# A change to a kernel

A Trainium2 kernel in raw Bass. Each change is traced through the code before it is run; then its result is given, and at the end why.

## The inputs

From the reference program:

~~~python
kernel_name = 'mk_xattn_ffn_d4_seqx_r8_9b6396'
~~~

The reference program's inputs, by name, type and shape:

~~~text
x: float32 [16, 128, 256]
ctx_512: float32 [16, 128, 64]
L0_xattn_Wc: float32 [256, 256]
L0_xattn_bc: float32 [256]
L0_ffn_router_w: float32 [2048, 256]
L0_ffn_router_b: float32 [2048]
L0_ffn_expert_w: float32 [8, 256, 256]
L0_ffn_expert_b: float32 [8, 256]
L1_xattn_Wq: float32 [2048, 256]
L1_xattn_w_kc_q: float32 [16, 128, 192]
L1_xattn_w_kc_kv: float32 [16, 128, 64]
L1_xattn_W_qr: float32 [16, 192, 64]
L1_xattn_W_kr: float32 [16, 64, 64]
L1_xattn_Wo: float32 [256, 2048]
L1_ffn_w_gate: float32 [704, 256]
L1_ffn_w_up: float32 [704, 256]
L1_ffn_w_down: float32 [256, 704]
L1_ffn_up_reorder_index: int32 [256]
L1_ffn_down_reorder_index: int32 [704]
L2_xattn_Wq: float32 [2048, 256]
L2_xattn_w_kc_q: float32 [16, 128, 192]
L2_xattn_w_kc_kv: float32 [16, 128, 64]
L2_xattn_W_qr: float32 [16, 192, 64]
L2_xattn_W_kr: float32 [16, 64, 64]
L2_xattn_Wo: float32 [256, 2048]
L2_ffn_gate_w: float32 [16, 256]
L2_ffn_u: float32 [1024, 256]
L2_ffn_g: float32 [1024, 256]
L2_ffn_d: float32 [256, 1024]
L3_xattn_Wq: float32 [256, 256]
L3_xattn_Wkv_expand: float32 [512, 64]
L3_xattn_Wout: float32 [256, 256]
L3_ffn_gate_w: float32 [256, 16]
L3_ffn_expert_bias: float32 [16]
L3_ffn_shared_gate_w: float32 [256, 128]
L3_ffn_shared_up_w: float32 [256, 128]
L3_ffn_shared_down_w: float32 [128, 256]
L3_ffn_experts_gate_up: float32 [16, 256, 256]
L3_ffn_experts_down: float32 [16, 128, 256]
~~~

## The kernel

This version passes the check below. Parts that the changes do not touch are left out, as marked.

~~~python
from contextlib import ExitStack
import numpy as np
import concourse.bass as bass
from concourse import mybir
F32 = mybir.dt.float32
BF16 = mybir.dt.bfloat16
I32 = mybir.dt.int32
ALU = mybir.AluOpType
ACT = mybir.ActivationFunctionType
AX = mybir.AxisListType
P = 128
TILES = 16
D = 256
KC = D // P
H = 16
DC = 64
# ... lines 17 to 84 left out
def first(i):
    return type(i) is int and i == 0
def last(i, ahead):
    return type(i) is int and i + ahead >= TILES
def row(t, i):
    return t[:, bass.ds(i, 1), :].rearrange("p a n -> p (a n)")
def cols(ap, n):
    return ap.rearrange("p (k a) -> p k a", a=1).to_broadcast([ap.shape[0], ap.shape[1], n])
def build(nc, ins, out, stop=99):
    ctx = ExitStack()
    with ctx:
        def sb(name, shape, dt=F32):
            return ctx.enter_context(nc.sbuf_tensor(name, shape, dt))
        scope, owned = [ctx], []
        def sems(prefix, names):
            made = {n: scope[-1].enter_context(nc.semaphore(prefix + "_" + n)) for n in names.split()}
            owned.extend(made.values())
            return made
        cat, cn = const_layout()
# ... lines 104 to 120 stand in the diff
        RS = sb("RS", [P, TILES])
        st6 = sb("st6", [P, 6])
        mv = sb("mv", [P, 2])
        vr = sb("vr", [P, 1])
        mhalf = sb("mhalf", [P, 1])
# ... lines 126 to 131 stand in the diff
        ps = ctx.enter_context(nc.psum_tensor("ps", [P, 8, 512], F32))
        def const(name, rows=P):
            o, w = cat[name]
            return C[0:rows, o:o + w]
        ident, ones, pair = const("ident"), const("ones"), const("pair")
        G = sems("g", "consts x ctx out half wl kv kvt kvs b w bs b3 one3")
# ... lines 138 to 140 left out
            def take(self, n, rows=P):
                a = arena[0:rows, self.at:self.at + n]
                self.at += n
                assert self.at <= ARN, self.at
                return a
        LN_STEPS = 1
        def norm_dve(dve, st, S, i, turned="xT"):
# ... lines 148 to 150 left out
            dve.sem_inc(S["seen"], 1)
            dve.bn_aggr(mv[:, :], st6[:, :]).then_inc(S["mv"], 1)
            dve.wait_ge(S["mv"], i + 1)
            dve.tensor_scalar(vr[:, :], mv[:, 1:2], EPS, None, ALU.add).then_inc(S["var"], 1)
            dve.wait_ge(S["rstd"], i + 1)
            if not first(i):
                dve.wait_ge(S[turned], i)
            dve.tensor_scalar(xn[:, :], xt, mv[:, 0:1], rstd[:, 0:1], ALU.subtract, ALU.mult).then_inc(S["xn"], 1)
        def norm_pool(pool, S, i):
            pool.wait_ge(S["var"], i + 1)
            pool.tensor_tensor(rstd[:, :], vr[:, :], mhalf[:, :], ALU.pow).then_inc(S["rstd"], 1)
        def norm_pe(pe, S, i):
            pe.wait_ge(S["xn"], i + 1)
            for c in range(KC):
                t = pe.transpose(ps[:, 4, c * P:(c + 1) * P], xn[:, c * P:(c + 1) * P], ident)
            t.then_inc(S["xT"], 1)
# ... lines 167 to 174 stand in the diff
                dve.tensor_reduce(mx[:, 4 * b:4 * b + 4], sc, AX.X, ALU.max).then_inc(S["mx"], 1)
# ... lines 176 to 194 stand in the diff
        def exp_act(act, S, i, scale, b):
            act.wait_ge(S["sub"], 4 * i + (b + 1))
            act.activation(prb[:, 4 * b:4 * b + 4, :], prb[:, 4 * b:4 * b + 4, :], ACT.Exp, scale=scale).then_inc(S["exp"], 1)
# ... lines 198 to 247 stand in the diff
            norm_dve(dve, None, S, 0)
            front(0)
            after(0)
            softmax_dve(dve, S, 0)
            norm_dve(dve, None, S, 1)
            front(1)
            with dve.Fori(0, LAST - 1) as i:
# ... lines 255 to 309 stand in the diff
                    early(i)
            norm_pe(pe, S, 0)
            begin(0)
            front(0)
            scores(0)
            norm_pe(pe, S, 1)
            begin(1)
            front(1)
            with pe.Fori(0, LAST - 1) as i:
# ... lines 319 to 331 stand in the diff
            kr = A.take(TILES * 2 * DC).rearrange("p (t n) -> p t n", t=TILES)
            t1 = A.take(TILES * DC).rearrange("p (t n) -> p t n", t=TILES)
            @block.sync
            def _(sp):
                sp.dma_start(C[:, :], ins["consts"]).then_inc(G["consts"], 16)
                sp.dma_start(CTX[:, :, :], ins["ctx"]).then_inc(G["ctx"], 16)
                sp.dma_start(X[:, :, :], ins["x"]).then_inc(G["x"], 16)
# ... lines 339 to 347 stand in the diff
                dve.wait_ge(G["consts"], 16)
                dve.wait_ge(G["ctx"], 16)
                hc = DC // 2
                def tab(name, a, b):
                    return const(name)[:, a:b].rearrange("p (a n) -> p a n", a=1).to_broadcast([P, TILES, b - a])
                st(dve.tensor_tensor(t1[:, :, 0:hc], CTX[:, :, hc:DC], tab("sink", 0, hc), ALU.mult))
                st(dve.tensor_tensor(t1[:, :, hc:DC], CTX[:, :, 0:hc], tab("sink", hc, DC), ALU.mult))
# ... lines 355 to 361 stand in the diff
                for q in range(4):
                    for k in range(4):
                        t = pe.transpose(ps[:, q, k * P:(k + 1) * P], kr[:, 4 * q + k, :], ident)
                    t.then_inc(G["kvt"], 1)
            @block.scalar
            def _(act):
                for q in range(4):
                    act.wait_ge(G["kvt"], q + 1)
# ... lines 370 to 376 stand in the diff
        parts = A.take(3 * N0 // P).bitcast(BF16).rearrange("p (k m n) -> p k m n", k=3, m=2)
        b3 = A.take(N0, 3).bitcast(BF16)
        ones3 = A.take(P // 2, 3).bitcast(BF16)
        AFTER_F0 = A.at
        def load_f0(sp):
            for m, n in enumerate(("b0r", "b0e")):
                sp.dma_start(b16[:, m, :], ins[n].rearrange("a (p n) -> (a p) n", p=P)).then_inc(G["b"], 16)
            for n, t in (("w0r", rw), ("w0e", ew)):
                sp.dma_start(t, ins[n]).then_inc(G["w"], 16)
            sp.wait_ge(G["bs"], 6)
            for k in range(3):
                for m in range(2):
                    sp.dma_start(b3[k:k + 1, m * N0:(m + 1) * N0].rearrange("a (p n) -> a p n", p=P),
                                 parts[:, k, m, :]).then_inc(G["b3"], 16)
        def split_bias(pool):
            st = Steps(pool, G["bs"])
            pool.memset(ones3, 1.0).then_inc(G["one3"], 1)
            pool.wait_ge(G["b"], 32)
# ... lines 395 to 397 left out
            pool.wait_ge(G["one3"], 1)
        def layer0_attn():
            S = sems("a0", NORM + " " + TAIL + " w kd pl vc seen2 xb")
            A = Arena()
# ... lines 402 to 408 stand in the diff
                def _(sp):
                    sp.dma_start(rep, ins["ctx_rep"]).then_inc(S["w"], 16)
                    sp.dma_start(wc, ins["w0c"]).then_inc(S["w"], 16)
                    sp.dma_start(bc, ins["b0c"]).then_inc(S["w"], 16)
                    load_f0(sp)
                @block.gpsimd
# ... lines 415 to 423 stand in the diff
                    def front(i):
# ... lines 425 to 436 stand in the diff
                    def keys(i):
# ... lines 438 to 444 stand in the diff
                    def scores(i):
                        pe.wait_ge(S["xnT"], i + 1)
# ... lines 447 to 463 stand in the diff
            def experts(n):
                return A.take(n * D).rearrange("p (e o) -> p e o", e=n)
            xTs = [xnT[:, :, :], A.take(KC * P).rearrange("p (c s) -> p c s", c=KC)]
            L = [b[:, :, :].rearrange("p h t -> p (h t)").rearrange("p (e o) -> p e o", e=E0) for b in (prb, prT)]
# ... lines 468 to 470 left out
            assert A0.at <= AFTER_A0
# ... lines 472 to 485 left out
            with nc.Block() as block:
                @block.gpsimd
                def _(pool):
                    def body(i, u):
# ... lines 490 to 494 left out
                        pool.sem_inc(S["pl"], 1)
                        pool.tensor_tensor(EX[u], L[u], bc(hi1, E0), ALU.subtract).then_inc(S["sub"], 1)
                        pool.wait_ge(S["ex"], i + 1)
                        pool.sem_inc(S["pl"], 1)
                        pool.tensor_tensor(df, df, ones[:, 0:1].to_broadcast([P, D]), ALU.add).then_inc(S["ex1"], 1)
                        pool.wait_ge(S["mask"], i + 1)
                        pool.wait_ge(S["exps"], i + 1)
                        pool.sem_inc(S["pl"], 1)
# ... lines 503 to 507 left out
                def _(pe):
                    pe.wait_ge(G["w"], 32)
                    pe.wait_ge(G["b3"], 96)
                    pe.wait_ge(G["one3"], 1)
# ... lines 512 to 526 left out
                    def logits(i, u):
                        pe.wait_ge(S["xnT"], i + 1)
                        def free(q):
                            if q and not first(i):
                                pe.wait_ge(S["lgs"], 4 * i + (q - 3))
                        maps(i, u, rw, 0, 0, free, S["lg"])
                    def outputs(i, u):
                        def free(q):
                            if not first(i):
                                pe.wait_ge(S["fin"], E0 * i + (2 * q + 2 - E0))
# ... lines 537 to 548 left out
                def _(act):
                    def columns(i, u):
                        act.wait_ge(S["xT"], i + 1)
                        act.activation(xTs[u], ps[:, 0, 0:KC * P].rearrange("p (c s) -> p c s", c=KC), ACT.Copy).then_inc(S["xnT"], 1)
                    def keep(i, u, q):
                        act.wait_ge(S["lg"], 4 * i + (q + 1))
                        if q == 0 and not (type(i) is int and i < 2):
                            act.wait_ge(S["me"], i - 1)
                            act.sem_inc(S["seen"], 1)
                        act.activation(L[u][:, 2 * q:2 * q + 2, :], ps[:, q, :].rearrange("p (e o) -> p e o", e=2), ACT.Copy).then_inc(S["lgs"], 1)
                    def body(i, u):
# ... lines 560 to 564 left out
                        act.wait_ge(S["sub"], i + 1)
# ... lines 566 to 577 left out
                def _(dve):
                    net = Steps(dve, S["net"], 9)
                    fin = Steps(dve, S["fin"], E0)
                    def norm(i):
# ... lines 582 to 584 left out
                        dve.sem_inc(S["seen"], 1)
                        dve.bn_aggr(mv[:, :], st6[:, :]).then_inc(S["mv"], 1)
                        dve.wait_ge(S["mv"], i + 1)
                        dve.tensor_scalar(vr[:, :], mv[:, 1:2], EPS, None, ALU.add).then_inc(S["var"], 1)
                    def normalise(i):
# ... lines 590 to 592 left out
                        dve.tensor_scalar(xn[:, :], row(X, i), mv[:, 0:1], rstd[:, 0:1], ALU.subtract, ALU.mult).then_inc(S["xn"], 1)
                    def two_largest(i, u):
# ... lines 595 to 604 left out
                        if not first(i):
                            dve.wait_ge(S["sub"], i)
# ... lines 607 to 629 left out
                    def body(i, u):
# ... lines 631 to 639 left out
                        dve.reciprocal(wt, df).then_inc(S["wt"], 1)
# ... lines 641 to 648 left out
        def latent_attn(layer):
            S = sems(f"a{layer}", NORM + " " + TAIL + " wr wv wkq wq f fs r rTs kc vc ql qp qs seen2")
            rot = layer == 2
            A = Arena()
            bf = A.take(8 * D)
            af = A.take(KC * H * 2 * HQ if rot else KC * H * DC)
            dm = A.take(2 * H * DC, HQ).rearrange("p (c h d) -> p c h d", c=2, h=H)
            keep = A.at
            wq = A.take(H * D).rearrange("p (h n) -> p h n", h=H)
            if rot:
                kq = A.take(H * 2 * HQ).rearrange("p (h q) -> p h q", h=H)
            else:
                kq = A.take(2 * H * P, HQ).rearrange("p (c h k) -> p c h k", c=2, h=H)
            wo = A.take(H * D).rearrange("p (h n) -> p h n", h=H)
            kv = A.take(H * DC).rearrange("p (h d) -> p h d", h=H)
# ... lines 664 to 670 stand in the diff
                def _(sp):
                    n = str(layer)
                    sp.dma_start(qr[0], ins[f"w{n}qr"][:, 0:8 * 2 * HQ]).then_inc(S["wr"], 16)
                    sp.dma_start(qr[1], ins[f"w{n}qr"][:, 8 * 2 * HQ:]).then_inc(S["wr"], 16)
                    sp.dma_start(kr, ins[f"w{n}kr"]).then_inc(S["wr"], 16)
                    sp.dma_start(kv, ins[f"w{n}kv"]).then_inc(S["wv"], 16)
                    sp.dma_start(wo, ins[f"w{n}o"]).then_inc(S["wv"], 16)
# ... lines 678 to 680 left out
                def _(pe):
                    pe.wait_ge(S["wr"], 48)
                    for c in range(2):
                        for h in range(H):
                            q = qr[h // 8].rearrange("p (h q) -> p h q", h=8)[:, h % 8, c * HQ:(c + 1) * HQ]
                            t = pe.matmul(ps[0:HQ, 2 * c + h // 8, (h % 8) * DC:(h % 8 + 1) * DC], q, kr[:, h, :], start=True, stop=True)
# ... lines 687 to 714 left out
                def _(act):
                    act.wait_ge(S["f"], 1)
                    act.activation(dm, ps[0:HQ, 0:4, :].rearrange("p (c b) (h d) -> p c (b h) d", c=2, d=DC), ACT.Copy).then_inc(S["fs"], 1)
                    act.wait_ge(S["f"], 2)
                    act.activation(bf.rearrange("p (b n) -> p b n", b=4), ps[:, 4:8, :], ACT.Copy).then_inc(S["fs"], 1)
                    if not rot:
                        act.wait_ge(S["f"], 3)
                        act.activation(mh, ps[:, 0:2, :].rearrange("p b (h d) -> p (b h) d", d=DC), ACT.Copy).then_inc(S["fs"], 1)
                        act.wait_ge(S["f"], 4)
                        act.activation(af.rearrange("p (b n) -> p b n", b=4), ps[:, 4:8, :], ACT.Copy).then_inc(S["fs"], 1)
                    else:
                        for q in range(KC * H // 2):
                            act.wait_ge(S["f"], 3 + q)
                            act.activation(af[:, q * 4 * HQ:(q + 1) * 4 * HQ], ps[:, q % 8, 0:4 * HQ], ACT.Copy).then_inc(S["fs"], 1)
# ... lines 729 to 731 left out
            G8 = H // 2
            with nc.Block() as block:
                @block.gpsimd
                def _(pool):
                    def front(i):
                        if not first(i):
                            pool.wait_ge(S["sc"], 4 * i)
                        pool.sem_inc(S["seen2"], 1)
                        pool.tensor_copy(kcur[:, 0:P], row(KVT, i)).then_inc(S["kc"], 1)
                        if rot:
                            for g in range(G8):
                                if g >= 2:
                                    pool.wait_ge(S["r"], G8 * i + (g - 1))
# ... lines 745 to 754 stand in the diff
                        if rot:
                            for g in range(G8):
                                q = ps[0:HQ, 4 + g % 2, :].rearrange("p (f k s) -> p f k s", f=2, k=2)
                                dve.wait_ge(S["ql"], G8 * i + (g + 1))
                                if g >= 2:
                                    dve.wait_ge(S["qs"], 2 * G8 * i + (2 * g - 2))
                                for f in range(2):
                                    dve.tensor_tensor(qc[:, g % 2, f, :, :], q[:, f, :, :], tab("cosq", f), ALU.mult)
                                    dve.tensor_tensor(qs[:, g % 2, 1 - f, :, :], q[:, 1 - f, :, :], tab("sinq", 1 - f), ALU.mult).then_inc(S["qp"], 1)
# ... lines 764 to 777 stand in the diff
                        if g >= 2:
                            pe.wait_ge(S["qp"], 2 * G8 * i + (2 * g - 2))
                        for f in range(2):
                            for k in range(2):
                                for c in range(KC):
                                    o = (c * H + 2 * g + k) * 2 * HQ + f * HQ
                                    t = pe.matmul(ps[0:HQ, 4 + g % 2, (2 * f + k) * P:(2 * f + k + 1) * P], af[:, o:o + HQ], xnT[:, c, :], start=(c == 0), stop=(c == KC - 1))
                        t.then_inc(S["ql"], 1)
                    def rotated(i, g):
                        for f in range(2):
                            pe.wait_ge(S["qs"], 2 * G8 * i + (2 * g + f + 1))
                            for k in range(2):
                                t = pe.matmul(ps[DC * k:DC * k + DC, 6 + g // 4, (g % 4) * P:(g % 4 + 1) * P], dm[:, f, 2 * g + k, :],
# ... lines 791 to 795 left out
                    def front(i):
                        if rot:
                            for g in range(1, G8):
                                queries(i, g)
                                rotated(i, g - 1)
                            rotated(i, G8 - 1)
                        else:
                            pe.wait_ge(S["xnT"], i + 1)
                            for q in range(2):
                                for k in range(4):
                                    for c in range(KC):
                                        m = 4 * q + k
                                        t = pe.matmul(ps[:, 5 + q, k * P:(k + 1) * P], af[:, c * 1024 + m * P:c * 1024 + (m + 1) * P], xnT[:, c, :],
                                                      start=(c == 0), stop=(c == KC - 1))
                                t.then_inc(S["r"], 1)
                    def scores(i):
# ... lines 812 to 830 stand in the diff
            A = Arena()
# ... lines 832 to 853 left out
            with nc.Block() as block:
# ... lines 855 to 859 left out
                def _(pool):
                    pool.wait_ge(S["idx"], 16)
                    for n, src in (("g", "w1gate"), ("u", "w1up")):
                        for c in range(FC1):
                            pool.indirect_dma_start(nat[n][:, c, :], None, ins[src], bass.IndirectOffsetOnAxis(ap=idx[:, c:c + 1], axis=0)).then_inc(S["ga"], 16)
# ... lines 865 to 913 left out
                def _(act):
                    for k, n in enumerate("dgu"):
# ... lines 916 to 918 left out
                        act.activation(ws[n], flat[:, 0:w], ACT.Copy).then_inc(S["bcs"], 1)
                        act.wait_ge(S["qT"], k + 1)
                        if n == "d":
                            act.activation(qT["d"][:, 0:FC1 - 1, :], psb[:, 0:(FC1 - 1) * D].rearrange("p (c n) -> p c n", n=D), ACT.Copy)
                            act.activation(qT["d"][0:FL1, FC1 - 1, :], psb[0:FL1, (FC1 - 1) * D:FC1 * D], ACT.Copy).then_inc(S["qTs"], 1)
                        else:
                            act.activation(qT[n], psb[:, 0:2048].rearrange("p (c n) -> p c n", c=2)[:, :, 0:FF1], ACT.Copy).then_inc(S["qTs"], 1)
                    act.wait_ge(S["qTs"], 3)
            with nc.Block() as block:
# ... lines 928 to 932 left out
                def _(dve):
# ... lines 934 to 960 left out
                    def result(i):
# ... lines 962 to 965 left out
                        dve.tensor_tensor(row(X, i), row(X, i), V[:, 0:D], ALU.add).then_inc(S["xo"], 1)
                        dve.wait_ge(S["xo"], i + 1)
                    def step(i):
                        gate_up(i)
                        if not first(i):
                            result(i - 1)
                        if not last(i, 1):
                            rows_in(i + 1)
                        hidden(i)
# ... lines 975 to 1087 left out
        def top_two(dve, st, Z, s1, s2, w, m1, m2, top):
            first = const("first").rearrange("p (a e) -> p a e", a=1).to_broadcast([P, TILES, E2])
# ... lines 1090 to 1099 left out
        def layer2_ffn():
            S = sems("f2", "seen bn mv var rstd xn xT xnT dve w xt lg lgs ex vt vts cnt gs q qs vm vmt vms rt rts g u rb sil ir o xo warm")
# ... lines 1102 to 1107 left out
            T, add = (A.take(1).bitcast(I32) for _ in range(2))
# ... lines 1109 to 1129 left out
            with nc.Block() as block:
# ... lines 1131 to 1136 left out
                def _(dve):
# ... lines 1138 to 1155 left out
                    with dve.Fori(0, DIGITS) as b:
# ... lines 1157 to 1161 left out
                        dve.tensor_reduce(cnt[:, 0:3], m3, AX.X, ALU.add).then_inc(S["cnt"], 1)
# ... lines 1163 to 1172 left out
                    dve.tensor_reduce(cnt[:, 1:2], eq, AX.X, ALU.add).then_inc(S["cnt"], 1)
# ... lines 1174 to 1187 left out
                def _(pe):
                    pe.wait_ge(S["vt"], 1)
                    pe.transpose(ps[:, 4, 0:P], m, ident).then_inc(S["vt"], 1)
# ... lines 1191 to 1197 left out
                    pe.transpose(ps[:, 4, P:2 * P], V, ident).then_inc(S["vmt"], 1)
# ... lines 1199 to 1202 left out
            with nc.Block() as block:
                @block.tensor
                def _(pe):
                    pe.wait_ge(S["w"], 64)
                    with pe.Fori(0, TILES // GT) as i:
# ... lines 1208 to 1219 left out
                        for k in range(GT):
                            if k >= 2:
                                pe.wait_ge(S["xo"], GT * i + (k - 1))
# ... lines 1223 to 1234 left out
                def _(dve):
                    st = Steps(dve, S["q"], 8)
                    with dve.Fori(0, TILES // GT) as i:
# ... lines 1238 to 1245 left out
                        for k in range(GT):
                            dve.wait_ge(S["o"], GT * i + (k + 1))
                            xk = X[:, bass.ds(i * GT + k, 1), :].rearrange("p a n -> p (a n)")
                            dve.tensor_tensor(xk, ps[:, 6 + k % 2, 0:D], xk, ALU.add).then_inc(S["xo"], 1)
                        dve.wait_ge(S["xo"], GT * i + GT)
                        st.end()
        def layer3_attn():
            S = sems("a3", "seen bn mv var rstd xn xT xnT sc dve " + TAIL + " w kd cc qk qks v vs on seen2")
            A = Arena()
            wq, wo = A.take(KC * D), A.take(KC * D)
            wk, wv = A.take(D, DC), A.take(D, DC)
            ct = A.take(TILES * P, DC).rearrange("p (t s) -> p t s", t=TILES)
            idb = A.take(P // 2).bitcast(BF16)
            cab = A.take(P).bitcast(BF16).rearrange("p (k t) -> p k t", k=2)
# ... lines 1260 to 1266 stand in the diff
                    for n, t in (("w3q", wq), ("w3o", wo), ("w3k", wk), ("w3v", wv), ("ctx_t", ct)):
# ... lines 1268 to 1294 stand in the diff
                        act.wait_ge(S["qk"], i + 1)
                        act.activation(qT, ps[:, 5, 0:KC * P].rearrange("p (c s) -> p c s", c=KC), ACT.Copy).then_inc(S["qks"], 1)
# ... lines 1297 to 1303 stand in the diff
                    pe.wait_ge(S["on"], 3)
                    def front(i):
                        pe.wait_ge(S["cc"], i + 1)
                        if not first(i):
                            pe.wait_ge(S["vs"], i)
                        pe.matmul(ps[:, 6, 0:D], ccur, wv, start=True, stop=True).then_inc(S["v"], 1)
                        pe.wait_ge(S["xnT"], i + 1)
                        for m in range(2):
                            for c in range(KC):
                                pe.matmul(ps[:, 5, m * P:(m + 1) * P], wq[:, c * D + m * P:c * D + (m + 1) * P], xnT[:, c, :], start=(c == 0), stop=(c == KC - 1))
                        for m in range(2):
                            t = pe.matmul(ps[:, 5, (2 + m) * P:(3 + m) * P], wk[:, m * P:(m + 1) * P], ccur, start=True, stop=True)
                        t.then_inc(S["qk"], 1)
                    def scores(i):
                        pe.wait_ge(S["qks"], i + 1)
# ... lines 1319 to 1326 stand in the diff
                                t = pe.matmul(o, idb, cab, start=False, stop=True)
# ... lines 1328 to 1336 stand in the diff
            gw = A.take(KC * E2)
            eb = A.take(E2)
# ... lines 1339 to 1348 left out
            with nc.Block() as block:
                @block.sync
                def _(sp):
                    for n, t in (("w3gate", gw), ("b3", eb), ("w3sgu", sgu), ("w3sd", sdn), ("w3gu", gu), ("w3dn", dn)):
                        src = ins[n]
                        if n == "b3":
                            src = src.to_broadcast([P, E2])
                        sp.dma_start(t, src).then_inc(S["w"], 16)
# ... lines 1357 to 1359 left out
            with nc.Block() as block:
                @block.scalar
                def _(act):
                    act.activation(LG, LG, ACT.Exp, scale=-1.0).then_inc(S["ex"], 1)
# ... lines 1364 to 1379 left out
            with nc.Block() as block:
                @block.tensor
                def _(pe):
                    pe.wait_ge(S["w"], 96)
                    def down(i, e):
                        pe.wait_ge(S["h"], NE * i + (e + 1))
                        if e >= 2:
                            pe.wait_ge(S["xo"], NE * i + (e - 1))
# ... lines 1388 to 1414 left out
                def _(dve):
                    def add(i, e):
                        dve.wait_ge(S["o"], NE * i + (e + 1))
                        if e >= 1:
                            dve.wait_ge(S["xo"], NE * i + e)
# ... lines 1420 to 1427 left out
                        t.then_inc(S["xo"], 1)
                    with dve.Fori(0, TILES // GT) as i:
# ... lines 1430 to 1438 left out
                        dve.wait_ge(S["xo"], NE * i + NE)
# ... lines 1440 to 1452 left out
        with nc.Block() as block:
            @block.sync
            def _(sp):
                sp.dma_start(out, X[:, :, :]).then_inc(G["out"], 16)
                sp.wait_ge(G["out"], 16)
STOP = 99
def kernel(**inputs):
# ... lines 1460 to 1498 left out
    ins = {k: nc.dram_tensor("in_" + k, v.shape, mybir.dt.from_np(v.dtype), kind="ExternalInput").ap() for k, v in a.items()}
# ... lines 1500 to 1503 left out
~~~

## The check

Each version is built for the chip and then run in the instruction-level simulator with its race detector on. The run must end, and the outputs must be finite and agree with the reference within bounds. A version can fail by a data race, a semaphore race, a deadlock, NaN or inf, wrong values, a read of memory that it has not written, or a refusal by the build. The simulator fills memory that was never written with NaN and refuses most reads of bytes that still belong to an earlier tile.

## Change 1, to the kernel above

~~~diff
--- before.py
+++ after.py
@@ -104,17 +104,17 @@
         X = sb("X", [P, TILES, D])
         C = sb("C", [P, cn])
         CTX = sb("CTX", [P, TILES, DC])
-        KVA = sb("KVA", [P, TILES, DC + 1])
+        KVA = sb("KVA", [P, TILES, DC])
         KVT = sb("KVT", [P, TILES, P])
         xn = sb("xn", [P, D])
         xnT = sb("xnT", [P, KC, P])
         prb = sb("prb", [P, H, P])
         prT = sb("prT", [P, H, P])
-        cN = sb("cN", [P, H * DC])
+        kfold = sb("kfold", [P, H * DC])
         cT = sb("cT", [P, H * DC])
         rT = sb("rT", [P, 8, P])
         kcur = sb("kcur", [P, 512])
-        vcur = sb("vcur", [P, H * 17])
+        vcur = sb("vcur", [P, H * 48])
         ST = sb("ST", [P, TILES, 6])
         MV = sb("MV", [P, TILES, 2])
         VR = sb("VR", [P, TILES])
@@ -126,6 +126,7 @@
         rstd = sb("rstd", [P, 1])
         warm = sb("warm", [P, 1])
         mx = sb("mx", [P, H])
+        sums = sb("sums", [P, H])
         rden = sb("rden", [P, H])
         ARN = 29000
         arena = sb("arena", [P, ARN])
@@ -167,8 +168,13 @@
         def norm_act(act, S, i):
             act.wait_ge(S["xT"], i + 1)
             act.activation(xnT[:, :, :], ps[:, 4, 0:KC * P].rearrange("p (c s) -> p c s", c=KC), ACT.Copy).then_inc(S["xnT"], 1)
-        TAIL = "mx sub exp prT prTs pv rden cN cT cTs o xo"
+        TAIL = "mx sub exp sum rden nrm prT prTs pv cTs o xo"
         def softmax_dve(dve, S, i):
+            def denominators(b):
+                dve.wait_ge(S["exp"], 4 * i + (b + 1))
+                dve.tensor_reduce(sums[:, 4 * b:4 * b + 4], prb[:, 4 * b:4 * b + 4, :], AX.X, ALU.add).then_inc(S["sum"], 1)
+                dve.wait_ge(S["sum"], 4 * i + (b + 1))
+                dve.reciprocal(rden[:, 4 * b:4 * b + 4], sums[:, 4 * b:4 * b + 4]).then_inc(S["rden"], 1)
             for b in range(4):
                 sc = ps[:, b, :].rearrange("p (k t) -> p k t", k=4)
                 dve.wait_ge(S["sc"], 4 * i + (b + 1))
@@ -176,19 +182,14 @@
                 dve.wait_ge(S["mx"], 4 * i + (b + 1))
                 dve.tensor_tensor(prb[:, 4 * b:4 * b + 4, :], sc, cols(mx[:, 4 * b:4 * b + 4], P),
                                   ALU.subtract).then_inc(S["sub"], 1)
-        def divide_dve(dve, S, i, w, cN_of):
+                if b:
+                    denominators(b - 1)
+            denominators(3)
+        def divide_pool(pool, S, i):
             for b in range(4):
-                pv = ps[:, b, 0:4 * w].rearrange("p (k d) -> p k d", k=4)
-                dve.wait_ge(S["pv"], 4 * i + (b + 1))
-                dve.reciprocal(rden[:, 4 * b:4 * b + 4].rearrange("p (k a) -> p k a", a=1), pv[:, :, w - 1:w]).then_inc(S["rden"], 1)
-                dve.wait_ge(S["rden"], 4 * i + (b + 1))
-                r = cols(rden[:, 4 * b:4 * b + 4], w - 1)
-                if w == 17:
-                    r = r.rearrange("p (c v) d -> p c v d", c=2)
-                    pv = pv.rearrange("p (c v) d -> p c v d", c=2)
-                    dve.tensor_tensor(cN_of(b), pv[:, :, :, 0:w - 1], r, ALU.mult).then_inc(S["cN"], 1)
-                else:
-                    dve.tensor_tensor(cN_of(b), pv[:, :, 0:w - 1], r, ALU.mult).then_inc(S["cN"], 1)
+                pool.wait_ge(S["rden"], 4 * i + (b + 1))
+                pool.tensor_tensor(prb[:, 4 * b:4 * b + 4, :], prb[:, 4 * b:4 * b + 4, :], cols(rden[:, 4 * b:4 * b + 4], P),
+                                   ALU.mult).then_inc(S["nrm"], 1)
         def add_out_dve(dve, S, i):
             dve.wait_ge(S["o"], i + 1)
             dve.tensor_tensor(row(X, i), ps[:, 7, 0:D], row(X, i), ALU.add).then_inc(S["xo"], 1)
@@ -198,50 +199,51 @@
         def prT_act(act, S, i, b):
             act.wait_ge(S["prT"], 4 * i + (b + 1))
             act.activation(prT[:, 4 * b:4 * b + 4, :], ps[:, b, :].rearrange("p (k t) -> p k t", k=4), ACT.Copy).then_inc(S["prTs"], 1)
-        def cT_act(act, S, i, n):
-            g = min(n, 4)
-            for q in range(n // g):
-                act.wait_ge(S["cT"], (n // g) * i + (q + 1))
-                act.activation(cT[:, q * g * P:(q + 1) * g * P], ps[:, 5 + q, 0:g * P], ACT.Copy).then_inc(S["cTs"], 1)
-        def weigh_pe(pe, S, i, w, v_of):
+        def cT_act(act, S, i, halves, w):
+            for q in range(halves):
+                act.wait_ge(S["pv"], halves * i + (q + 1))
+                act.activation(cT[:, q * w:(q + 1) * w], ps[:, 5 + q, 0:w], ACT.Copy).then_inc(S["cTs"], 1)
+        def weigh_pe(pe, S, i, free, value):
             def turn(b):
-                pe.wait_ge(S["exp"], 4 * i + (b + 1))
+                pe.wait_ge(S["nrm"], 4 * i + (b + 1))
                 for k in range(4):
                     t = pe.transpose(ps[:, b, k * P:(k + 1) * P], prb[:, 4 * b + k, :], ident)
                 t.then_inc(S["prT"], 1)
             turn(0)
+            if not last(i, 1):
+                free(i + 1)
             for b in range(4):
                 if b < 3:
                     turn(b + 1)
                 pe.wait_ge(S["prTs"], 4 * i + (b + 1))
-                for k in range(4):
-                    t = pe.matmul(ps[:, b, k * w:(k + 1) * w], prT[:, 4 * b + k, :], v_of(b, k), start=True, stop=True)
-                t.then_inc(S["pv"], 1)
-        def project_pe(pe, S, i, n, wout, free=None, between=None):
-            g = min(n, 4)
-            if free is not None:
-                free()
-            for q in range(n // g):
-                pe.wait_ge(S["cN"], 4 * i + (4 if n == 2 else 2 * q + 2))
-                for k in range(g):
-                    c = q * g + k
-                    t = pe.transpose(ps[:, 5 + q, k * P:(k + 1) * P], cN[:, c * P:(c + 1) * P], ident)
-                t.then_inc(S["cT"], 1)
+                value(b)
+        def narrow_value(pe, S, stationary):
+            def value(b):
+                for c in range(2):
+                    for v in range(2):
+                        t = pe.matmul(ps[32 * b:32 * b + 32, 5, c * P:(c + 1) * P], stationary(c, b, v), prT[:, 4 * b + 2 * c + v, :],
+                                      start=(v == 0), stop=(v == 1))
+                if b == 3:
+                    t.then_inc(S["pv"], 1)
+            return value
+        def project_pe(pe, S, i, halves, n, wout, between=None):
             if between is not None:
                 between()
-            for q in range(n // g):
-                pe.wait_ge(S["cTs"], (n // g) * i + (q + 1))
+            if not first(i):
+                pe.wait_ge(S["xo"], i)
+            g = n // halves
+            for q in range(halves):
+                pe.wait_ge(S["cTs"], halves * i + (q + 1))
                 for k in range(g):
                     c = q * g + k
                     t = pe.matmul(ps[:, 7, 0:D], cT[:, c * P:(c + 1) * P], wout[:, c * D:(c + 1) * D],
                                   start=(c == 0), stop=(c == n - 1))
             t.then_inc(S["o"], 1)
         LAST = TILES - 1
-        def attn_vector(dve, S, front, after, w, cN_of):
+        def attn_vector(dve, S, front, after):
             def step(i):
                 if not last(i, 2):
                     norm_dve(dve, None, S, i + 2)
-                divide_dve(dve, S, i, w, cN_of)
                 after(i + 1)
                 softmax_dve(dve, S, i + 1)
                 add_out_dve(dve, S, i)
@@ -255,55 +257,58 @@
                 step(i)
                 front(i + 2)
             step(LAST - 1)
-            divide_dve(dve, S, LAST, w, cN_of)
             add_out_dve(dve, S, LAST)
             dve.wait_ge(S["xo"], TILES)
-        def gpsimd_order(pool, S, front, dst, src):
-            def values(i):
-                pool.wait_ge(S["pv"], 4 * i)
-                pool.sem_inc(S["seen2"], 1)
-                pool.tensor_copy(dst, row(src, i)).then_inc(S["vc"], 1)
+        def attn_gpsimd(pool, S, early, values, front):
             norm_pool(pool, S, 0)
+            early(0)
+            values(0)
             front(0)
-            pool.tensor_copy(dst, src[:, 0, :]).then_inc(S["vc"], 1)
+            divide_pool(pool, S, 0)
             norm_pool(pool, S, 1)
+            early(1)
             front(1)
             with pool.Fori(0, LAST - 1) as i:
                 norm_pool(pool, S, i + 2)
+                early(i + 2)
                 values(i + 1)
+                divide_pool(pool, S, i + 1)
                 front(i + 2)
             values(LAST)
-        def attn_scalar(act, S, front, scale, n, keys=lambda i: None):
+            divide_pool(pool, S, LAST)
+        def copy_values(pool, S, halves, dst, src):
+            def values(i):
+                if not first(i):
+                    pool.wait_ge(S["pv"], halves * i)
+                    pool.sem_inc(S["seen2"], 1)
+                pool.tensor_copy(dst, row(src, i)).then_inc(S["vc"], 1)
+            return values
+        def attn_scalar(act, S, front, scale, halves, w, keys=lambda i: None):
             def weigh(i):
-                prT_act(act, S, i, 0)
+                for b in range(4):
+                    prT_act(act, S, i, b)
+                cT_act(act, S, i, halves, w)
+            def exponentials(i, then):
+                exp_act(act, S, i, scale, 0)
+                exp_act(act, S, i, scale, 1)
+                then()
                 exp_act(act, S, i, scale, 2)
-                prT_act(act, S, i, 1)
                 exp_act(act, S, i, scale, 3)
-                prT_act(act, S, i, 2)
-                prT_act(act, S, i, 3)
-            def step(i):
-                weigh(i)
-                exp_act(act, S, i + 1, scale, 0)
-                exp_act(act, S, i + 1, scale, 1)
-                if not last(i, 2):
-                    norm_act(act, S, i + 2)
-                cT_act(act, S, i, n)
-                if not last(i, 2):
-                    keys(i + 2)
-            norm_act(act, S, 0)
-            keys(0)
+            def normalised(i):
+                norm_act(act, S, i)
+                keys(i)
+            normalised(0)
             front(0)
-            exp_act(act, S, 0, scale, 0)
-            exp_act(act, S, 0, scale, 1)
-            norm_act(act, S, 1)
-            keys(1)
+            exponentials(0, lambda: None)
+            normalised(1)
             front(1)
             with act.Fori(0, LAST - 1) as i:
-                step(i)
+                weigh(i)
+                exponentials(i + 1, lambda: normalised(i + 2))
                 front(i + 2)
-            step(LAST - 1)
+            weigh(LAST - 1)
+            exponentials(LAST, lambda: None)
             weigh(LAST)
-            cT_act(act, S, LAST, n)
         def attn_tensor(pe, S, front, scores, weigh, project, early=None):
             def begin(i):
                 if early is not None:
@@ -319,13 +324,13 @@
                 weigh(i)
                 scores(i + 1)
                 norm_pe(pe, S, i + 2)
-                project(i, True, lambda: begin(i + 2))
+                project(i, lambda: begin(i + 2))
                 front(i + 2)
             weigh(LAST - 1)
             scores(LAST)
-            project(LAST - 1, True, None)
+            project(LAST - 1, None)
             weigh(LAST)
-            project(LAST, False, None)
+            project(LAST, None)
         NORM = "bn seen mv var rstd xn xT xnT sc dve"
         with nc.Block() as block:
             A = Arena()
@@ -339,9 +344,8 @@
             @block.gpsimd
             def _(pool):
                 pool.memset(mhalf[:, :], -0.5).then_inc(G["half"], 1)
-                pool.memset(KVA[:, :, DC:DC + 1], 1.0).then_inc(G["half"], 1)
                 pool.memset(warm[:, :], 0.0).then_inc(G["half"], 1)
-                pool.wait_ge(G["half"], 3)
+                pool.wait_ge(G["half"], 2)
             @block.vector
             def _(dve):
                 st = Steps(dve, G["kv"])
@@ -355,7 +359,7 @@
                 st(dve.tensor_tensor(kr[:, :, 0:DC], CTX[:, :, :], tab("cosk", 0, DC), ALU.mult))
                 st(dve.tensor_tensor(kr[:, :, 0:DC], kr[:, :, 0:DC], t1, ALU.add))
                 st(dve.tensor_copy(kr[:, :, DC:2 * DC], kr[:, :, 0:DC]))
-                st(dve.tensor_copy(KVA[:, :, 0:DC], kr[:, :, 0:DC]))
+                st(dve.tensor_copy(KVA[:, :, :], kr[:, :, 0:DC]))
             @block.tensor
             def _(pe):
                 pe.wait_ge(G["kv"], 6)
@@ -370,7 +374,7 @@
                     act.activation(KVT[:, 4 * q:4 * q + 4, :], ps[:, q, :].rearrange("p (k t) -> p k t", k=4), ACT.Copy).then_inc(G["kvs"], 1)
                 act.wait_ge(G["kvs"], 4)
         N0 = E0 * D
-        AFTER_A0 = 6200
+        AFTER_A0 = 7940
         A = Arena(AFTER_A0)
         rw, ew = A.take(KC * N0), A.take(KC * N0)
         b16 = A.take(2 * N0 // P).rearrange("p (m n) -> p m n", m=2)
@@ -402,7 +406,7 @@
             wc = A.take(KC * D)
             bc = A.take(D)
             rep = A.take(KC * TILES * P).rearrange("p (c t s) -> p c t s", c=KC, t=TILES)
-            va = A.take(TILES * 68).rearrange("p (t n) -> p t n", t=TILES)
+            va = A.take(TILES * 4 * 48).rearrange("p (t n) -> p t n", t=TILES)
             kd = kcur[:, :].rearrange("p (c v s) -> p c v s", c=2, v=2)
             with nc.Block() as block:
                 @block.sync
@@ -415,9 +419,10 @@
                 def _(pool):
                     v4 = va.rearrange("p t (g n) -> p t g n", g=4)
                     pool.wait_ge(G["ctx"], 16)
-                    pool.memset(v4[:, :, :, 16:17], 1.0).then_inc(S["pl"], 1)
+                    pool.memset(va, 0.0).then_inc(S["pl"], 1)
+                    pool.wait_ge(S["pl"], 1)
                     for g in range(4):
-                        pool.tensor_copy(v4[:, :, g, 0:16], CTX[:, :, 16 * g:16 * g + 16]).then_inc(S["pl"], 1)
+                        pool.tensor_copy(v4[:, :, g, 16:32], CTX[:, :, 16 * g:16 * g + 16]).then_inc(S["pl"], 1)
                     pool.wait_ge(S["pl"], 5)
                     split_bias(pool)
                     pool.wait_ge(S["w"], 48)
@@ -425,12 +430,11 @@
                         pool.wait_ge(S["xn"], i + 1)
                         pool.sem_inc(S["seen2"], 1)
                         pool.tensor_tensor(row(X, i), row(X, i), bc, ALU.add).then_inc(S["xb"], 1)
-                    gpsimd_order(pool, S, front, vcur[:, 0:68], va)
+                    attn_gpsimd(pool, S, lambda i: None, copy_values(pool, S, 1, vcur[:, 0:4 * 48], va), front)
                 @block.vector
                 def _(dve):
                     dve.wait_ge(G["x"], 16)
-                    cN_v = cN[:, 0:D].rearrange("p (c j v d) -> p c j v d", c=2, j=4, v=2)
-                    attn_vector(dve, S, lambda i: None, lambda i: dve.wait_ge(S["xb"], i + 1), 17, lambda b: cN_v[:, :, b, :, :])
+                    attn_vector(dve, S, lambda i: None, lambda i: dve.wait_ge(S["xb"], i + 1))
                 @block.scalar
                 def _(act):
                     act.wait_ge(S["w"], 48)
@@ -438,7 +442,7 @@
                         src = rep[:, :, bass.ds(i, 1), :].rearrange("p c a s -> p c (a s)")
                         for v in range(2):
                             act.activation(kd[:, :, v, :], src, ACT.Copy, scale=pair[:, v:v + 1]).then_inc(S["kd"], 1)
-                    attn_scalar(act, S, lambda i: None, 0.25, 2, keys)
+                    attn_scalar(act, S, lambda i: None, 0.25, 1, D, keys)
                 @block.tensor
                 def _(pe):
                     pe.wait_ge(S["w"], 48)
@@ -447,17 +451,17 @@
                         pe.wait_ge(S["kd"], 2 * i + 2)
                         for j in range(4):
                             r = slice(32 * j, 32 * j + 32)
-                            if not first(i):
-                                pe.wait_ge(S["cN"], 4 * i + (j - 3))
                             for c in range(2):
                                 t = pe.matmul(ps[:, j, c * 256:(c + 1) * 256], xnT[r, c, :],
                                               kcur[r, c * 256:(c + 1) * 256], start=True, stop=True)
                             t.then_inc(S["sc"], 1)
+                    def stationary(c, b, v):
+                        g = (8 * c + 2 * b) // 4
+                        return vcur[:, 48 * g + 16 * (1 - v):48 * g + 16 * (1 - v) + 32]
                     def weigh(i):
                         pe.wait_ge(S["vc"], i + 1)
-                        weigh_pe(pe, S, i, 17,
-                                 lambda j, k: vcur[:, 17 * ((8 * (k // 2) + 2 * j) // 4):17 * ((8 * (k // 2) + 2 * j) // 4) + 17])
-                    attn_tensor(pe, S, lambda i: None, scores, weigh, lambda i, free, between: project_pe(pe, S, i, 2, wc))
+                        weigh_pe(pe, S, i, lambda i: None, narrow_value(pe, S, stationary))
+                    attn_tensor(pe, S, lambda i: None, scores, weigh, lambda i, between: project_pe(pe, S, i, 1, 2, wc))
         def layer0_ffn():
             S = sems("f0", "bn seen mv var rstd xn xT xnT lg lgs net m1 d ex sub exps me mask ex1 wt fin ce eo xo pl")
             A = Arena(AFTER_F0)
@@ -664,7 +668,7 @@
             pflat = prb[:, :, :].rearrange("p h t -> p (h t)")
             pflat2 = prT[:, :, :].rearrange("p h t -> p (h t)")
             qr = [pflat[0:DC, 0:8 * 2 * HQ], pflat2[0:DC, 0:8 * 2 * HQ]]
-            kr = cN[0:DC, :].rearrange("p (h d) -> p h d", h=H)
+            kr = kfold[0:DC, :].rearrange("p (h d) -> p h d", h=H)
             mh = cT[:, :].rearrange("p (h d) -> p h d", h=H)
             with nc.Block() as block:
                 @block.sync
@@ -745,10 +749,9 @@
                                 for f in range(2):
                                     pool.wait_ge(S["qp"], 2 * G8 * i + (2 * g + f + 1))
                                     pool.tensor_tensor(qr2[:, g % 2, f, :, :], qc[:, g % 2, f, :, :], qs[:, g % 2, 1 - f, :, :], ALU.add).then_inc(S["qs"], 1)
-                    gpsimd_order(pool, S, front, vcur[:, 0:DC + 1], KVA)
+                    attn_gpsimd(pool, S, lambda i: None, copy_values(pool, S, 2, vcur[:, 0:DC], KVA), front)
                 @block.vector
                 def _(dve):
-                    cN_v = cN[:, :].rearrange("p (a k v d) -> p a k v d", a=2, k=4, v=2)
                     def tab(name, f):
                         return const(name, HQ)[:, f * P:(f + 1) * P].rearrange("p (a s) -> p a s", a=1).to_broadcast([HQ, 2, P])
                     def front(i):
@@ -764,14 +767,14 @@
                         else:
                             dve.wait_ge(S["r"], 2 * i + 2)
                             dve.tensor_copy(rT[:, 4:8, :], ps[:, 6, :].rearrange("p (m s) -> p m s", m=4)).then_inc(S["rTs"], 1)
-                    attn_vector(dve, S, front, lambda i: None, DC + 1, lambda b: cN_v[:, b // 2, :, b % 2, :])
+                    attn_vector(dve, S, front, lambda i: None)
                 @block.scalar
                 def _(act):
                     def front(i):
                         for q in range(2 if rot else 1):
                             act.wait_ge(S["r"], G8 * i + (4 * q + 4) if rot else 2 * i + 1)
                             act.activation(rT[:, 4 * q:4 * q + 4, :], ps[:, (6 if rot else 5) + q, :].rearrange("p (m s) -> p m s", m=4), ACT.Copy).then_inc(S["rTs"], 1)
-                    attn_scalar(act, S, front, 1.0, 8)
+                    attn_scalar(act, S, front, 1.0, 2, 512)
                 @block.tensor
                 def _(pe):
                     def queries(i, g):
@@ -812,19 +815,22 @@
                         pe.wait_ge(S["rTs"], 2 * i + 2)
                         pe.wait_ge(S["kc"], i + 1)
                         for a in range(2):
-                            if not first(i):
-                                pe.wait_ge(S["cN"], 4 * i + (2 * a - 2))
                             for k in range(4):
                                 for v in range(2):
                                     r = slice(DC * v, DC * v + DC)
                                     t = pe.matmul(ps[:, 2 * a + v, k * P:(k + 1) * P], rT[r, 4 * a + k, :], kcur[r, 0:P], start=True, stop=True)
                                     if k == 3:
                                         t.then_inc(S["sc"], 1)
+                    def value(b):
+                        r = slice(DC * (b % 2), DC * (b % 2) + DC)
+                        t = pe.matmul(ps[r, 5 + b // 2, :], vcur[:, 0:DC], prT[:, 4 * b:4 * b + 4, :].rearrange("p k t -> p (k t)"), start=True, stop=True)
+                        if b % 2:
+                            t.then_inc(S["pv"], 1)
                     def weigh(i):
                         pe.wait_ge(S["vc"], i + 1)
-                        weigh_pe(pe, S, i, DC + 1, lambda b, k: vcur[:, 0:DC + 1])
+                        weigh_pe(pe, S, i, lambda n: pe.wait_ge(S["rTs"], 2 * n + 2), value)
                     attn_tensor(pe, S, front, scores, weigh,
-                                lambda i, free, between: project_pe(pe, S, i, 8, bf, (lambda: pe.wait_ge(S["rTs"], 2 * i + 4)) if free else None, between),
+                                lambda i, between: project_pe(pe, S, i, 2, 8, bf, between),
                                 first_queries if rot else None)
         def layer1_ffn():
             S = sems("f1", NORM + " warm dve2 idx wd ga pq qT qTs dg bc bcs ax xq xqT xqTs gu sgu sil ts tq tT tTs o xo rq hq rs")
@@ -1260,7 +1266,7 @@
             qT = A.take(KC * P).rearrange("p (c s) -> p c s", c=KC)
             kd = kcur[:, :].rearrange("p (c v s) -> p c v s", c=2, v=2)
             ccur = rT[0:DC, 0, :]
-            v17 = vcur[:, :].rearrange("p (h n) -> p h n", h=H)
+            v48 = vcur[:, :].rearrange("p (h n) -> p h n", h=H)
             with nc.Block() as block:
                 @block.sync
                 def _(sp):
@@ -1268,27 +1274,25 @@
                         sp.dma_start(t, ins[n]).then_inc(S["w"], 16)
                 @block.gpsimd
                 def _(pool):
-                    pool.memset(v17[:, :, 16:17], 1.0).then_inc(S["on"], 1)
+                    pool.memset(vcur[:, :], 0.0).then_inc(S["on"], 1)
                     pool.wait_ge(S["w"], 80)
-                    def front(i):
-                        norm_pool(pool, S, i)
+                    def context(i):
                         if not first(i):
                             pool.wait_ge(S["qk"], i)
                             pool.sem_inc(S["seen2"], 1)
                         pool.tensor_copy(ccur, row(ct, i)).then_inc(S["cc"], 1)
-                    front(0)
-                    with pool.Fori(0, TILES - 1) as i:
-                        front(i + 1)
+                    attn_gpsimd(pool, S, context, lambda i: None, lambda i: None)
                 @block.vector
                 def _(dve):
                     dve.tensor_copy(idb, ident).then_inc(S["on"], 1)
                     dve.tensor_copy(cab, const("causal").rearrange("p (a t) -> p a t", a=1).to_broadcast([P, 2, P])).then_inc(S["on"], 1)
-                    cN_v = cN[:, 0:D].rearrange("p (c j v d) -> p c j v d", c=2, j=4, v=2)
                     dve.wait_ge(S["on"], 3)
                     def after(i):
+                        if not first(i):
+                            dve.wait_ge(S["pv"], i)
                         dve.wait_ge(S["v"], i + 1)
-                        dve.tensor_copy(v17[:, :, 0:16], ps[:, 6, 0:D].rearrange("p (h n) -> p h n", h=H)).then_inc(S["vs"], 1)
-                    attn_vector(dve, S, lambda i: None, after, 17, lambda b: cN_v[:, :, b, :, :])
+                        dve.tensor_copy(v48[:, :, 16:32], ps[:, 6, 0:D].rearrange("p (h n) -> p h n", h=H)).then_inc(S["vs"], 1)
+                    attn_vector(dve, S, lambda i: None, after)
                 @block.scalar
                 def _(act):
                     def front(i):
@@ -1297,7 +1301,7 @@
                         for v in range(2):
                             act.activation(kd[:, :, v, :], ps[:, 5, KC * P:2 * KC * P].rearrange("p (c s) -> p c s", c=KC), ACT.Copy,
                                            scale=pair[:, v:v + 1]).then_inc(S["kd"], 1)
-                    attn_scalar(act, S, front, 0.25, 2)
+                    attn_scalar(act, S, front, 0.25, 1, D)
                 @block.tensor
                 def _(pe):
                     pe.wait_ge(S["w"], 80)
@@ -1319,8 +1323,6 @@
                         pe.wait_ge(S["kd"], 2 * i + 2)
                         for j in range(4):
                             r = slice(32 * j, 32 * j + 32)
-                            if not first(i):
-                                pe.wait_ge(S["cN"], 4 * i + (j - 3))
                             for c in range(2):
                                 o = ps[:, j, c * 256:(c + 1) * 256]
                                 pe.matmul(o, qT[r, c, :], kcur[r, c * 256:(c + 1) * 256], start=True, stop=False)
@@ -1328,9 +1330,10 @@
                             t.then_inc(S["sc"], 1)
                     def weigh(i):
                         pe.wait_ge(S["vs"], i + 1)
-                        weigh_pe(pe, S, i, 17, lambda j, k: v17[:, 8 * (k // 2) + 2 * j + k % 2, :])
+                        weigh_pe(pe, S, i, lambda n: pe.wait_ge(S["kd"], 2 * n + 2),
+                                 narrow_value(pe, S, lambda c, b, v: v48[:, 8 * c + 2 * b + v, 16 * (1 - v):16 * (1 - v) + 32]))
                     attn_tensor(pe, S, front, scores, weigh,
-                                lambda i, free, between: project_pe(pe, S, i, 2, wo, (lambda: pe.wait_ge(S["kd"], 2 * i + 4)) if free else None, between))
+                                lambda i, between: project_pe(pe, S, i, 1, 2, wo, between))
         def layer3_ffn():
             S = sems("f3", "seen bn mv var rstd xn xT xnT dve w xt lg lgs ex g u sil h o xo warm")
             A = Arena()
~~~

### Trace

1. Hunks in order.
   - Buffers: `KVA` loses its ones column, `cN` becomes `kfold`, `vcur` grows to 768 columns, `sums` is new.
   - `TAIL` drops `cN cT` and adds `sum nrm`.
   - `softmax_dve` gains `denominators`. `divide_dve` becomes `divide_pool`, which scales `prb` in place.
   - `cT_act` reads banks 5 and 6 on `pv`. `weigh_pe` waits `nrm`, calls `free(i+1)`, then `value(b)`. `narrow_value` writes bank 5. `project_pe` waits `xo`, then `cTs`.
   - The gpsimd and scalar drivers are reordered; the vector driver drops `divide_dve` and the tensor driver drops an argument of its `project` calls.
   - Setup block: `half` counts 2. `AFTER_A0` is 7940.
   - Layer 0: `va` uses 48-wide slots. Latent layers: `value` writes 64 partitions of bank 5 or 6. Layer 3: `v48`, a `context` helper, and a `pv` wait in `after`.

2. Space. `vcur` gains 496 words, `sums` 16, and `KVA` loses 16, so about 2 KiB per partition is added. The total cannot be formed because `cn` is not printed. Arena in layer 0: `wc` 512, `bc` 256, `rep` 4096, `va` 16·192 = 3072, sum 7936, under 7940. The prefetched `rw` starts at 7940, so there is no overlap. `AFTER_F0` moves up by 1740: with E0 = 8 (2048 words of `prb` over D = 256) it is 7940+8192+32+48+2048+64 = 18324. That leaves 10676 words for `layer0_ffn`, whose takes are left out. `TAIL` has 12 names before and after, so semaphore pressure is unchanged.

3. Names. `kr = kfold[0:DC, :]` has 1024 columns for `(h d)` and is loaded by the DMA on `wr`. The setup memset count is 2, matching `wait_ge(G["half"], 2)`. `KVA[:, :, :]` receives `kr[:, :, 0:DC]`, and `row(KVA, i)` has 64 columns for `vcur[:, 0:DC]`. The removed ones column has no printed reader.

4. Layer 0 values. Is the pairing of heads right? Scores put slot 4j+2c+v from feature rows 32j+16v of chunk c, which is head 8c+2j+v. `stationary` takes 32 columns from 48g+16 for v=0 (value, then zeros) and from 48g for v=1 (zeros, then value). g = (8c+2b)//4 is the same for both v. Output rows 32b+16v of column block c match `wc` chunk c. The memset of `va` to 0.0 is followed by a wait at 1, and four copies bring `pl` to 5, so every byte read is written. `copy_values` carries all 192 columns.

5. Accumulation in bank 5. For each b, (c=0,v=0) starts, v=1 adds, then c=1 starts. The second start clears the written bits of quadrant b, but the c=0 group is finished. The Trainium skill's PSUM page says the clear touches bits, not data, and only the quadrants written. The other quadrants keep their results. Output bases 0, 32, 64 and 96 are legal column tiles.

6. Latent values. Slots are `ps[:, 2a+v, k]`, head 2(4a+k)+v. `value(b)` with b = 2a+v writes rows 64v of bank 5+a, column block k. `cT` chunk 4a+k then holds rows (v d), the order `bf` needed under the old `cN_v`. Output is 512 fp32, one bank. `pv` rises at b=1 and b=3, two per tile, matching `halves = 2`. In layers 0 and 3 it rises once, matching `halves = 1`.

7. Softmax chain on `prb`. Tile i, group b: DVE `sub`, scalar `exp`, DVE reduce after `exp` 4i+b+1, `sum`, reciprocal, `rden`, gpsimd multiply, `nrm`, PE transpose. Each read or overwrite has a wait. Does tile i+1's subtract overwrite `prb` early? It waits `sc`, raised by PE after all transposes of tile i, and the TensorE page says matmuls complete in program order. The same chain protects `sums`, `rden` and `mx`. Gpsimd touches only SBUF here, and each core works on its own partitions.

8. Banks 0–3. `turn(b)` overwrites scores in bank b. Its `nrm` wait follows `sub`, so DVE has finished reading. `scores(i+1)` overwrites the transposes after `prTs` 4i+1 to 4i+4 were all waited in `weigh(i)`. The removed `cN` waits guarded PV results that no longer live there.

9. Banks 5 and 6 in latent layers. During `weigh(i)` they may hold front(i+1) queries. `free(i+1)` waits `rTs` ≥ 2(i+1)+2, so i=0 waits 4 and i=14 waits 32. At i=15 it is skipped, but `scores(15)` already waited 32. `front(i+2)` overwrites PV results only after `project(i)` waited `cTs` 2i+2. `begin(i+2)` runs before that wait, but query group 0 uses bank 4. Query group 7 of tile i+1 in bank 5 was read before its `qp`, `qs`, `r` and `rTs`.

10. Bank 7. `project(i)` waits `xo` ≥ i, so `add_out(i-1)` has read it. In the rotated layer the act read of bank 7 for tile i+1 is covered by `free(i+1)`. Rotated queries of i+2 reach bank 7 only after `qs`, which depends on DVE's `front(i+2)` products, issued after `add_out_dve(i)` on its FIFO. No collision opens.

11. Layer 3. `weigh(i)` overwrites bank 5 after `kd` ≥ 2(i+1)+2. Scalar FIFO order puts the `qT` copy before those. `after(i+1)` waits `pv` ≥ i+1, so PE has finished with `v48` of tile i. The `vcur` memset raises `on` together with two DVE copies, and both DVE and PE wait 3. `v48` windows use zeros on the correct side. `ccur` is rewritten after `qk` ≥ i.

12. `cT`, `prT`, `kcur`, `vcur`. `cT_act(i)` waits `pv` of tile i, which PE raises after `project(i-1)`. `prT_act(i,b)` waits a transpose behind weigh(i-1). Layer 0 `keys(i+2)` follows `norm_act(i+2)`, whose `xT` is behind `scores(i+1)`, so `kcur` is free. `values(i)` waits `pv` halves·i.

13. Cycle at start? Gpsimd: norm 0, early 0, values 0, front 0, divide 0, norm 1, early 1, front 1. Divide 0 needs DVE softmax 0 and scalar exponentials 0, which precede DVE norm 1 and scalar `normalised(1)`. PE issues scores 0 before norm 1. Layer 3's PE front 1 needs `cc` 2, from early 1 after divide 0, and scores 0 does not need front 1. No cycle.

14. Middle trip i=5. PE weigh 5 needs `nrm` 24 (gpsimd, previous trip), `prTs` (scalar weigh 5) and the front 6 copies (before scalar weigh 5). Then scores 6. DVE had norm 7 with gpsimd norm 7, then softmax 6. Scalar does exps 6.0 and 6.1, then `normalised(7)` after PE norm 7. DVE `denominators(0)` needs only exp 6.0, so sub 6.2 follows. PE project 5 waits `xnT` of tile 7 at most, then `o` releases `add_out(5)`. Gpsimd values 6 waits weigh 5, and divide 6 waits `rden`, already reachable. Gpsimd front 7 then meets DVE and PE front 7. In layer 0 DVE's `after(6)` uses `xb` 7 from gpsimd front 6, one trip earlier. It moves.

15. Last trip: step 14 waits `o` 15. Project 15 waits `xo` 15, from `add_out(14)`. Gpsimd ends with values 15 and divide 15. All counts are reached.

16. Weighing. The riskiest new access is PV into banks 5 and 6 while the next tile's queries may still be there. It closes on `free(i + 1)` with `rTs` or `kd`. No race, cycle, unwritten read or layout error was found. The remaining doubt is the unprinted space of `layer0_ffn` after the 1740-word shift. Forecast: the version passes.

Verdict before the run: it passes the check (chance of passing: 85 in 100).

### Result

The version passed the check.

## Why change 1 passed

A near version deadlocked:

~~~text
DeadlockException: Deadlock detected!
simulate(): machine quiescent with 22 timeline(s) still parked — deadlock:
  core 0 I-176: parked on SemWait { wait: SyncWait { sync_type: semaphore, id: 128, ant_name: Some("a0_rden"), wait_mode: sem_ge_imm, wait_value: Some(3), wait_reg: None }, receive_overhead_ns: 35 }
  core 0 I-285: parked on SemWait { wait: SyncWait { sync_type: semaphore, id: 126, ant_name: Some("a0_exp"), wait_mode: sem_ge_imm, wait_value: Some(3), wait_reg: None }, receive_overhead_ns: 7 }
[cut]
~~~

From that version to this one:

~~~diff
--- before.py
+++ after.py
@@ -300,5 +300,6 @@
             normalised(0)
             front(0)
-            exponentials(0, lambda: normalised(1))
+            exponentials(0, lambda: None)
+            normalised(1)
             front(1)
             with act.Fori(0, LAST - 1) as i:
~~~

The fragile place is the scalar prologue. `softmax_dve` now waits for exponentials itself: `denominators(2)` waits `exp` ≥ 3. The vector prologue issues `softmax_dve(dve, S, 0)` before `norm_dve(dve, None, S, 1)`. Scalar must therefore finish all four exponentials of tile 0 before it waits on tile 1's `xT`. Here `exponentials(0, lambda: None)` followed by `normalised(1)` does that.

The near version called `normalised(1)` between exponentials 1 and 2. `norm_act` then waits `xT` ≥ 2. PE needs `xn` 2 for that, and DVE issues it only after softmax 0, which waits `exp` 3, whose exponential scalar has not issued. The message shows waits on `a0_exp` 3 (likely DVE in `denominators(2)`) and on `a0_rden` 3 (likely gpsimd in `divide_pool`, which has received two). Scalar's own wait is not in the printed part of the message.

In the loop the interleaved form is sound. DVE's step issues `norm_dve(i + 2)` before `softmax_dve(i + 1)`, gpsimd starts its trip with `norm_pool(i + 2)`, and PE runs `norm_pe(i + 2)` after `scores(i + 1)`, which needs no later exponential.

The rule, from the code: an engine's instructions follow its issue order, so no wait may depend on something behind it. The message confirms the case.

On a chip. No chip run of this version is shown, and a pass in the simulator leaves that open.

The trace in hindsight. The forecast was right. Step 13 decided it: "which precede DVE norm 1 and scalar `normalised(1)`" is the order that the near version broke. Step 14 closed the loop's interleaved form with real counts (`nrm` 24, `xb` 7). Step 2 left open the takes of `layer0_ffn`, which are not printed, after a shift of 1740 words to 18324; the pass settles that the build found room. Step 16 ranked banks 5 and 6 as the riskiest access; that closes on `free(i + 1)`, but the known failure lay in the prologue of step 13.

To carry over. When a softmax step gains waits on another engine's exponentials, check the prologue separately from the loop: there the vector engine may issue the next tile's norm after the softmax, so the scalar engine must not wait on that norm between exponentials.
